# A change to a kernel

A Trainium2 kernel in raw Bass. Each change is traced through the code before it is run; then its result is given, and at the end why.

## The inputs

From the reference program:

~~~python
kernel_name = 'mk_sandwich_d4_jaxref_r8_a27c64'
~~~

The reference program's inputs, by name, type and shape:

~~~text
L0_attn_x: float32 [4, 512, 128]
L0_attn_w_qkv: float32 [384, 128]
L0_attn_w_proj: float32 [128, 128]
L0_attn_b_proj: float32 [128]
L0_attn_rel_bias_table: float32 [32, 16]
L0_ffn_wqkv: float32 [2, 128, 1536]
L0_ffn_q_scale: float32 [2, 64]
L0_ffn_k_scale: float32 [2, 64]
L0_ffn_wo: float32 [2, 512, 128]
L0_ffn_ln_g: float32 [2, 128]
L0_ffn_ln_b: float32 [2, 128]
L0_ffn_w1: float32 [2, 128, 682]
L0_ffn_b1: float32 [2, 682]
L0_ffn_w2: float32 [2, 341, 128]
L0_ffn_b2: float32 [2, 128]
L1_attn_gamma: float32 [128]
L1_attn_beta: float32 [128]
L1_attn_Wqkv: float32 [128, 384]
L1_attn_Wout: float32 [128, 128]
L1_ffn_gate_w: float32 [8, 128]
L1_ffn_gate_b: float32 [8]
L1_ffn_w1: float32 [8, 128, 512]
L1_ffn_b1: float32 [8, 512]
L1_ffn_w3: float32 [8, 128, 512]
L1_ffn_b3: float32 [8, 512]
L1_ffn_w2: float32 [8, 256, 128]
L1_ffn_b2: float32 [8, 128]
L1_ffn_sw1: float32 [128, 512]
L1_ffn_sb1: float32 [512]
L1_ffn_sw3: float32 [128, 512]
L1_ffn_sb3: float32 [512]
L1_ffn_sw2: float32 [256, 128]
L1_ffn_sb2: float32 [128]
L2_attn_w_qkv: float32 [384, 128]
L2_attn_w_proj: float32 [128, 128]
L2_attn_b_proj: float32 [128]
L2_attn_rpe_q_table: float32 [16, 8, 63]
L2_attn_rpe_k_table: float32 [16, 8, 63]
L2_attn_rpe_v_table: float32 [16, 63, 8]
L2_ffn_W1: float32 [8, 512, 128]
L2_ffn_W2: float32 [8, 128, 512]
L2_ffn_Wr: float32 [8, 128]
L3_attn_Wq: float32 [128, 128]
L3_attn_bq: float32 [128]
L3_attn_Wk: float32 [128, 128]
L3_attn_bk: float32 [128]
L3_attn_Wv: float32 [128, 128]
L3_attn_bv: float32 [128]
L3_attn_Wo: float32 [128, 128]
L3_attn_bo: float32 [128]
L3_attn_Wtq: float32 [2, 128]
L3_attn_btq: float32 [2]
L3_attn_Wfq: float32 [128, 2]
L3_attn_bfq: float32 [128]
L3_ffn_W_exp: float32 [128, 512]
L3_ffn_b_exp: float32 [512]
L3_ffn_up_weights: float32 [9, 256, 2, 2]
L3_ffn_up_bias: float32 [512]
L3_ffn_down_weights: float32 [9, 256, 2, 2]
L3_ffn_W_con: float32 [512, 128]
L3_ffn_b_con: float32 [128]
L3_ffn_down_bias: float32 [128]
~~~

## The kernel

This version passes the check below. Parts that the changes do not touch are left out, as marked.

~~~python
from contextlib import ExitStack
import numpy as np
import concourse.bass as bass
from concourse import mybir
F32 = mybir.dt.float32
ALU = mybir.AluOpType
ACT = mybir.ActivationFunctionType
AX = mybir.AxisListType.X
P = 128
D = 128
B = 4
N = 512
NT = N // P
T = B * NT
RING = 2 * NT
LN_EPS = 1e-5
# ... lines 17 to 43 left out
class Chain:
# ... lines 45 to 49 left out
    def wait(self):
        self.eng.wait_ge(self.sem, self.n)
    def link(self, ins):
        self.mark(ins)
        self.wait()
class LayerNorm:
    def __init__(self, s, half, tiles=NT, name="ln"):
# ... lines 57 to 64 left out
    def statistics(self, v, chain, src, n=NT, eps=LN_EPS):
        for t in range(n):
            chain.mark(v.bn_stats(self.stats[:, t, :], src(t)))
        chain.wait()
        for t in range(n):
            chain.mark(v.bn_aggr(self.mv[:, t, :], self.stats[:, t, :]))
        chain.wait()
        v.tensor_scalar(self.veps[:, 0:n], self.mv[:, 0:n, 1], eps, None, ALU.add).then_inc(self.var_ready, 1)
        self.n += 1
    def normalize(self, v, chain, src, dst, n=NT):
        v.wait_ge(self.rstd_ready, self.n)
        for t in range(n):
            chain.mark(v.tensor_scalar(dst(t), src(t), self.mv[:, t, 0:1], self.rstd[:, t:t + 1],
                                       ALU.subtract, ALU.mult))
# ... lines 79 to 83 left out
class RowNorm:
# ... lines 85 to 92 left out
    def statistics(self, v, chain, k, src):
        i = k % 2
        for t in range(NT):
            chain.mark(v.bn_stats(self.stats[:, i, t, :], src(t)))
        chain.wait()
        for t in range(NT):
            chain.mark(v.bn_aggr(self.mv[:, i, t, :], self.stats[:, i, t, :]))
        chain.wait()
        if k >= 2:
            v.wait_ge(self.rstd_ready, k - 1)
        v.tensor_scalar(self.veps[:, i, :], self.mv[:, i, :, 1], LN_EPS, None, ALU.add).then_inc(self.var_ready, 1)
    def normalize(self, v, chain, k, src, dst):
        i = k % 2
        v.wait_ge(self.rstd_ready, k + 1)
        for t in range(NT):
            chain.mark(v.tensor_scalar(dst(t), src(t), self.mv[:, i, t, 0:1], self.rstd[:, i, t:t + 1], ALU.subtract, ALU.mult))
# ... lines 109 to 112 left out
    def pipeline(self, v, chain, src, dst, ready, free=None):
        for b in range(B + 1):
            if b < B:
                self.statistics(v, chain, b, lambda t: src(b, t))
            if b:
# ... lines 118 to 120 left out
                chain.wait()
# ... lines 122 to 166 left out
def l0_attn(nc, xs, c, w, scratch):
# ... lines 168 to 170 left out
    with ExitStack() as ctx:
        s = Stage(nc, ctx, "l0a")
        ln = RowNorm(s, c["half"])
# ... lines 174 to 199 left out
        ps_s = [s.ps(f"ps_s{i}", [P, N]) for i in range(2)]
# ... lines 201 to 211 left out
        with nc.Block() as block:
# ... lines 213 to 263 left out
            def _(v):
# ... lines 265 to 281 left out
                def bias_max(n, j, slot):
# ... lines 283 to 288 left out
                    v.tensor_tensor_reduce(sm[j % 4][:, :], ps_s[j % 2][:, :], tb[slot][:, off:off + N][:, ::-1], -1.0, 3e38,
# ... lines 290 to 300 left out
                def normalize(g, b, h):
                    r, o = rd[:, b % 2, :].unsqueeze(2), ps_q[b % 2].rearrange("p (t w) -> p t w", w=VW)
                    v.wait_ge(m["ot_ps"], g + 1)
                    v.reciprocal(r, o[:, :, HD:HD + 1]).then_inc(m["pool"], 1)
                    v.wait_ge(m["pool"], g + 1)
                    v.tensor_tensor(ao[:, b * NT:(b + 1) * NT, bass.ds(h * HD, HD)], o[:, :, 0:HD],
                                    r.broadcast_to([P, NT, HD]), ALU.mult).then_inc(m["o_done"], 1)
# ... lines 308 to 311 left out
                def late(j, i, first):
# ... lines 313 to 316 left out
                    if e == NT - 1 and not (first and g < 0):
                        normalize(i * (2 * B) + g, g % B, i * 2 + g // B)
# ... lines 319 to 334 left out
                for b in range(B + 1):
                    if b < B:
                        v.wait_ge(m["y_ps"], b + 1)
                        ch.link(v.tensor_tensor(y[:, b % 2, :, :], (ps_x, ps_s[0])[b % 2][:, :].rearrange("p (t d) -> p t d", d=D),
                                                bproj[:, :].unsqueeze(1).broadcast_to([P, NT, D]), ALU.add))
                        v.sem_inc(m["y_ready"], 1)
                        ln.statistics(v, ch, B + b, lambda t: y[:, b % 2, t, :])
                    if b:
                        ln.normalize(v, ch, B + b - 1, lambda t: y[:, (b - 1) % 2, t, :], lambda t: zb[:, (b - 1) % 2, t, :])
                        ch.wait()
                        xb = xs[:, (b - 1) * NT:b * NT, :]
                        ch.mark(v.tensor_tensor(xb, xb, zb[:, (b - 1) % 2, :, :], ALU.add))
                ch.wait()
            @block.scalar
            def _(a):
# ... lines 350 to 354 left out
                for n in range(2 * B):
                    i, b = n // B, n % B
                    a.wait_ge(m["qk_ps"], n + 1)
                    a.activation(parts[:, i, 0, b * N:(b + 1) * N], ps_s[n % 2][:, :], ACT.Copy,
# ... lines 359 to 383 left out
                for b in range(B):
# ... lines 385 to 387 left out
                    a.copy(aoT[:, b % 2, :], (ps_t, ps_s[1])[b % 2][:, :]).then_inc(m["aoT_ready"], 1)
            @block.tensor
            def _(pe):
# ... lines 391 to 407 left out
                for n in range(2 * B):
# ... lines 409 to 411 left out
                    pe.matmul(ps_s[n % 2][:, :], wT[:, i, :], zT[:, b * N:(b + 1) * N], start=True, stop=True).then_inc(m["qk_ps"], 1)
# ... lines 413 to 419 left out
                def scores(n, j, slot):
                    b, it = j // NT % B, j % NT
                    if not (isinstance(n, int) and n < 2):
                        pe.wait_ge(m["sm_ready"], n - 1)
                    else:
                        pe.wait_ge(m["res_ready"], 2 * B)
                    pe.matmul(ps_s[j % 2][:, :], qs[slot][:, b * N + it * P:b * N + (it + 1) * P],
                              ks[slot][:, b * N:(b + 1) * N], start=True, stop=True).then_inc(m["s_ps"], 1)
                def transposes(n, j, half):
                    pe.wait_ge(m["p_ready"], n + 1)
                    if half is not None:
# ... lines 431 to 461 left out
                def turn(i, first):
                    for j in range(2 * UNITS):
                        if j % UNITS == 0:
                            pe.wait_ge(turn_loaded[j // UNITS], i * (16 * LOADS) + 16 * LOADS)
                        scores(i * (2 * UNITS) + j, j, j // UNITS)
# ... lines 467 to 473 left out
                for b in range(B + 1):
                    if b < B:
                        if b >= 2:
                            pe.wait_ge(m["aoT_ready"], b - 1)
                        for t in range(NT):
                            last = pe.transpose((ps_t, ps_s[1])[b % 2][:, tile(t)], ao[:, b * NT + t, :], ident[:, :])
                        last.then_inc(m["at_ps"], 1)
                    if b:
# ... lines 482 to 484 left out
                        for t in range(NT):
                            last = pe.matmul((ps_x, ps_s[0])[(b - 1) % 2][:, tile(t)], aoT[:, (b - 1) % 2, tile(t)], wT[:, 3, :], start=True, stop=True)
# ... lines 487 to 490 left out
F_HEADS, F_HD, F_WIN = 8, 64, 64
# ... lines 492 to 496 left out
F_WINDOWS = N // F_WIN
# ... lines 498 to 501 left out
def rotary_tables():
# ... lines 503 to 507 left out
    scale = base[None, :] ** ((t - N // 2) / (F_WIN // 2))[:, None].astype(np.float64)
# ... lines 509 to 512 left out
def window_mask():
    i, c = np.arange(P)[:, None] % F_WIN, np.arange(P)[None, :]
    inner = (c >= i) & (c <= i + F_WIN)
    first = inner & ((np.arange(P)[:, None] >= F_WIN) | (c >= F_WIN))
    return np.stack([np.where(m, 0.0, NEG) for m in (inner, first)], axis=1).astype(np.float32)
F_SIDE = [
    (-8, 0, "shift", 0), (-8, 0, "q", 0), (-8, 1, "k", 0), (-7, 1, "v", 0),
    (-6, 0, "q", 1), (-6, 1, "k", 1), (-5, 0, "qT", 0), (-5, 0, "kT", 0), (-5, 1, "v", 1),
    (-4, 0, "q", 2), (-4, 1, "k", 2), (-3, 0, "qT", 1), (-3, 0, "kT", 1), (-3, 1, "v", 2),
    (-2, 0, "q", 3), (-2, 1, "k", 3), (-1, 0, "qT", 2), (-1, 0, "kT", 2), (-1, 1, "v", 3),
# ... lines 523 to 532 stand in the diff
    STEPS = LB * F_STEPS
    side, agenda, count = {}, {}, [0, 0]
    for step in range(F_FIRST, STEPS - F_STEPS + F_LAST + 1):
        for part in range(2):
            for offset, at, what, t in F_SIDE:
                lb, off = divmod(step - offset, F_STEPS)
                if off == 0 and at == part and 0 <= lb < LB:
# ... lines 540 to 543 left out
    with ExitStack() as ctx:
        s = Stage(nc, ctx, "l0f")
        ln = LayerNorm(s, c["half"])
# ... lines 547 to 560 left out
        identb = s.sb("identb", [P, P], BF16)
# ... lines 562 to 571 left out
        kT = s.sb("kT", [P, 2, F_PAIRS, F_WIN + N])
        vw = s.sb("vw", [P, 2, F_WINDOWS, F_HEADS, F_VW])
        mx = s.sb("mx", [P, 2, 2, 2])
        sd = s.sb("sd", [P, 2, 2, 2, P])
# ... lines 576 to 579 left out
        ht = s.sb("ht", [P, NT, D])
        hn = s.sb("hn", [P, NT, D])
        hnT = s.sb("hnT", [P, N])
# ... lines 583 to 586 left out
        ps_s = s.ps("ps_s", [P, 2, 512])
# ... lines 588 to 590 left out
        names = ("tab_loaded qkv_loaded loaded consts_ready r_ready side_ps0 side_ps1 side_read0 side_read1 sq_ready ss_ready rn_ready ct_ready st_ready "
                 "sum_ready qk_ready s_ps mx_ready sd_ready t_ps p_ready o_ps rr_ready on_ready wo_ps v_shifted "
# ... lines 593 to 599 left out
        def written(eng, lb, what, t=0):
# ... lines 601 to 603 left out
        def read(ins, lb, what, t=0):
            ins.then_inc(side_read[side[lb, what, t][0]], 1)
        def taken(eng, lb, what, t=0):
            bank, n = side[lb, what, t]
            eng.wait_ge(side_read[bank], n + 1)
# ... lines 609 to 611 left out
        def live(step):
            return 0 <= step < STEPS
        def due(step, offset):
            lb, off = divmod(step - offset, F_STEPS)
            return lb if off == 0 and 0 <= lb < LB else None
# ... lines 617 to 619 left out
        with nc.Block() as block:
            REST = 1 + F_DEPTH * (4 + 3 * len(F_CHUNKS))
            @block.sync
            def _(sp):
# ... lines 624 to 643 left out
                for lb in range(LB):
                    u = lb % 2
                    for t in range(NT):
                        taken(sp, lb, "v", t)
                    if lb == 0:
                        sp.wait_ge(m["zeroed"], 2)
                    sp.dma_start(vw[F_WIN:P, u, 0::2, :, :], vw[0:F_WIN, u, 1::2, :, :]).then_inc(m["v_shifted"], 16)
                    sp.dma_start(vw[0:F_WIN, u, 2::2, :, :], vw[F_WIN:P, u, 1:F_WINDOWS - 1:2, :, :]).then_inc(m["v_shifted"], 16)
            @block.gpsimd
            def _(g):
                g.memset(vw[0:F_WIN, :, 0, :, :], 0.0).then_inc(m["zeroed"], 1)
# ... lines 655 to 658 left out
                for step in steps():
                    for offset, t in F_ROTATE.items():
                        lb = due(step, offset)
                        if lb is None:
                            continue
                        l, n, u = lb // B, lb * NT + t, t % 2
                        taken(g, lb, "q", t)
                        taken(g, lb, "k", t)
# ... lines 667 to 669 left out
                        g.tensor_tensor(by_kind(ct[:, u, :, :]), by_kind(raw[:, u, :, :]),
                                        cs[:, l, :, t, :].unsqueeze(2).broadcast_to([P, 2, 8, F_HD]), ALU.mult).then_inc(m["ct_ready"], 1)
                        if n >= 2:
                            g.wait_ge(m["qk_ready"], n - 1)
                        for e in range(2):
                            last = g.tensor_tensor(by_kind(st[:, u, :, e * H:(e + 1) * H]), by_kind(raw[:, u, :, (1 - e) * H:(2 - e) * H]),
                                                   sn[:, l, :, t, e * H:(e + 1) * H].unsqueeze(2).broadcast_to([P, 2, 8, H]), ALU.mult)
                        last.then_inc(m["st_ready"], 1)
                    for offset, t in F_ROTATE.items():
                        lb = due(step, offset + 1)
                        if lb is None:
                            continue
                        n, u = lb * NT + t, t % 2
                        g.wait_ge(m["ss_ready"], n + 1)
# ... lines 684 to 695 stand in the diff
            def _(v):
                ch = Chain(v, m["dve"])
                ch.mark(v.memset(hT[D // 2:P, 0:1], 0.0))
                ch.mark(v.memset(h1T[D // 2:P, 0:1], 0.0))
                ch.mark(v.memset(kT[:, :, :, 0:F_WIN], 0.0))
                first.pipeline(v, ch, lambda b, t: xs[:, b * NT + t, :], lambda b, t: r[:, b * NT + t, :], m["r_ready"])
                v.wait_ge(m["tab_loaded"], 16 * (2 + 2 * F_DEPTH))
                ch.mark(v.tensor_copy(mask[:, :, :], maskf[:, :, :]))
                ch.mark(v.tensor_copy(identb[:, :], ident[:, :]))
                tabs = rot[:, :, :].rearrange("p a d -> p (a d)")[:, 0:ROT].rearrange("p (i k t d) -> p i k t d", i=2, k=2, d=F_HD)
                for l in range(F_DEPTH):
                    for i in range(2):
                        ch.mark(v.tensor_tensor(cs[:, l, i, :, :], tabs[:, i, 0, :, :],
                                                qks[:, l, i, :].unsqueeze(1).broadcast_to([P, NT, F_HD]), ALU.mult))
                        for e in range(2):
                            ch.mark(v.tensor_tensor(sn[:, l, i, :, e * H:(e + 1) * H], tabs[:, i, 1, :, e * H:(e + 1) * H],
# ... lines 712 to 725 stand in the diff
                            n, k = lb * NT + t, t % 2
                            v.wait_ge(m["rn_ready"], n + 1)
                            v.wait_ge(m["sum_ready"], n + 1)
                            if t >= 2:
                                taken(v, lb, "qT", t - 2)
                                taken(v, lb, "kT", t - 2)
                            elif lb:
                                taken(v, lb - 1, "qT", t + 2)
                                taken(v, lb - 1, "kT", t + 2)
                            v.tensor_tensor(qk[:, k, :, :], st[:, k, :, :], rn[:, k, :].unsqueeze(2).broadcast_to([P, 16, F_HD]),
                                            ALU.mult).then_inc(m["qk_ready"], 1)
                    if live(step):
# ... lines 738 to 744 stand in the diff
                        l, b = lb // B, lb % B
                        rb = r[:, b * NT:(b + 1) * NT, :]
                        ch.link(v.tensor_tensor(rb, rb, b2[:, l, :].unsqueeze(1).broadcast_to([P, NT, D]), ALU.add))
                        bank = written(v, lb, "y")
                        read(v.tensor_tensor(rb, rb, bank[:, :].rearrange("p (t d) -> p t d", d=D), ALU.add), lb, "y")
                        taken(v, lb, "y")
                        v.sem_inc(m["r_ready"], 1)
                    lb = due(step, F_SUM)
                    if lb is not None:
# ... lines 754 to 757 left out
                    for offset, t in F_ROTATE.items():
                        lb = due(step, offset + 1)
                        if lb is not None:
                            n, k = lb * NT + t, t % 2
                            v.wait_ge(m["sq_ready"], n + 1)
                            ch.link(v.tensor_reduce(ss[:, k, :], sq[:, :, :], AX, ALU.add))
                            v.tensor_scalar(ss[:, k, :], ss[:, k, :], 1e-24, None, ALU.max).then_inc(m["ss_ready"], 1)
                    if live(step - 2):
# ... lines 766 to 769 left out
                        v.reciprocal(rr[:, k, :].unsqueeze(2), o[:, :, F_HD:F_VW]).then_inc(m["rr_ready"], 1)
                        v.wait_ge(m["rr_ready"], n + 1)
                        if n // 2 >= 2:
                            taken(v, (n // 2 - 2) // NT, "oT", (n // 2 - 2) % NT)
                        v.tensor_tensor(on[:, n // 2 % 2, hq, :, :], o[:, :, 0:F_HD],
                                        rr[:, k, :].unsqueeze(2).broadcast_to([P, F_GROUP, F_HD]), ALU.mult).then_inc(m["on_ready"], 1)
                    for offset, t in F_ROTATE.items():
                        lb = due(step, offset + 1)
                        if lb is not None:
                            n, k = lb * NT + t, t % 2
# ... lines 780 to 790 stand in the diff
                    for lb, what, t in agenda.get((step, 0), []) + agenda.get((step, 1), []):
                        if what == "a":
                            l, (o, k) = lb // B, F_CHUNKS[t]
                            bank = written(v, lb, "a", t)
# ... lines 795 to 809 stand in the diff
                    a.copy(dst[0:D // 2, :], bank[0:D // 2, :])
                    return a.copy(dst[D // 2:P, 1:N], bank[D // 2:P, 0:N - 1])
                def side_reads(step, part):
                    for lb, what, t in agenda.get((step, part), []):
                        l, n, u = lb // B, lb * NT + t, t % 2
                        if what == "shift":
                            read(shifted(hT, written(a, lb, what)), lb, what)
                        if what in ("q", "k"):
# ... lines 818 to 823 left out
                            if i == 1:
                                taken(a, lb, "q", t)
                                taken(a, lb, "k", t)
# ... lines 827 to 839 left out
                        if what == "kT":
                            bank = written(a, lb, what, t)
                            read(a.copy(kT[:, lb % 2, :, F_WIN + t * P:F_WIN + (t + 1) * P],
# ... lines 843 to 848 left out
                        if what == "rT":
                            read(shifted(h1T, written(a, lb, what)), lb, what)
                        if what == "h":
                            bank = written(a, lb, what)
                            read(a.copy(ht[:, :, :], bank[:, :].rearrange("p (t d) -> p t d", d=D)), lb, what)
                        if what == "hnT":
                            bank = written(a, lb, what)
                            read(a.activation(hnT[:, :], bank[:, :], ACT.Identity, bias=gb[:, l, 1:2], scale=gb[:, l, 0:1]), lb, what)
# ... lines 857 to 866 left out
                for step in steps():
# ... lines 868 to 870 left out
                    if live(step - 1):
# ... lines 872 to 874 left out
            def _(pe):
                def side_work(step, part):
                    for lb, what, t in agenda.get((step, part), []):
# ... lines 878 to 882 left out
                        if what in ("shift", "rT"):
# ... lines 884 to 889 left out
                        if what in ("q", "k", "v"):
                            i = "qkv".index(what)
                            taken(pe, lb, "shift")
# ... lines 893 to 907 left out
                        if what == "h":
                            taken(pe, lb, "rT")
                            for i in range(NT):
                                last = pe.transpose(bank[:, tile(i)], h1T[:, tile(i)], ident[:, :])
                        if what == "hnT":
                            pe.wait_ge(m["hn_ready"], lb + 1)
                            for i in range(NT):
                                last = pe.transpose(bank[:, tile(i)], hn[:, i, :], ident[:, :])
                        if what in ("a", "g"):
                            taken(pe, lb, "hnT")
                            o, k = F_CHUNKS[t]
                            o += F_HID * (what == "g")
                            last = pe.matmul(bank[0:k, :], w1[:, l, o:o + k], hnT[:, :], start=True, stop=True)
                        if what == "y":
                            for q in range(len(F_CHUNKS)):
                                taken(pe, lb, "a", q)
                            for i in range(NT):
                                for q, (o, k) in enumerate(F_CHUNKS):
                                    last = pe.matmul(bank[:, tile(i)], hid[0:k, q, tile(i)], w2[0:k, l, q, :],
                                                     start=(q == 0), stop=(q == len(F_CHUNKS) - 1))
                        last.then_inc(side_ps[num], 1)
                def scores(n):
                    lb, t, hq, u = group(n)
# ... lines 931 to 947 stand in the diff
                def transposes(n):
                    u = n % 2
                    pe.wait_ge(m["sd_ready"], n + 1)
                    if n:
                        pe.wait_ge(m["p_ready"], n)
                    for h in range(F_GROUP):
                        last = pe.transpose(ps_p[:, tile(h)], sd[:, u, h % 2, h // 2, :], ident[:, :])
                    last.then_inc(m["t_ps"], 1)
                def values(n):
# ... lines 957 to 962 left out
                    for h in range(F_GROUP):
                        for k in range(2):
                            last = pe.matmul(ps_o[k * F_WIN:(k + 1) * F_WIN, u, h * F_VW:(h + 1) * F_VW],
                                             pT[:, u, h, k * F_WIN:(k + 1) * F_WIN],
                                             vw[:, lb % 2, 2 * t + k, hq * F_GROUP + h, :], start=True, stop=True)
                    last.then_inc(m["o_ps"], 1)
                def project(n):
                    lb, t = n // NT, n % NT
                    taken(pe, lb, "oT", t)
                    if t == 0 and lb:
                        pe.wait_ge(m["r1_ready"], lb)
                    for a in range(F_PAIRS):
# ... lines 975 to 985 stand in the diff
                    if live(step - 2):
                        values(step - 2)
                    if live(step - 4) and (step - 4) % 2 == 1:
                        project((step - 4) // 2)
                    side_work(step, 1)
L1_HEADS, L1_HD = 16, 8
DENOM_EPS = 1e-6
def l1_attn(nc, xs, c, w):
    with ExitStack() as ctx:
# ... lines 995 to 1013 left out
        ln = LayerNorm(s, c["half"])
# ... lines 1015 to 1027 left out
        with nc.Block() as block:
# ... lines 1029 to 1045 left out
            def _(v):
                ch = Chain(v, dve)
                ch.link(v.memset(va[:, :, :, D:D + 1], 1.0))
                def row_sums(b):
                    norm_x.statistics(v, ch, b, lambda t: xs[:, b * NT + t, :])
                def rows(b):
                    norm_x.normalize(v, ch, b, lambda t: xs[:, b * NT + t, :], lambda t: z[:, b * NT + t, :])
                    ch.wait()
                    norm_z.statistics(v, ch, b, lambda t: z[:, b * NT + t, :])
                def inputs(b):
                    norm_z.normalize(v, ch, b, lambda t: z[:, b * NT + t, :], lambda t: zn[:, b * NT + t, :])
                    ch.wait()
# ... lines 1058 to 1077 left out
                def attention(b):
                    for i in range(2):
                        v.wait_ge(o_ready, 2 * b + i + 1)
                        o, r = ps_o[i], rden[:, 2 * i:2 * i + 2, :]
                        ch.link(v.tensor_scalar(r, o[:, :, D:D + L1_HEADS], DENOM_EPS, None, ALU.add))
                        ch.link(v.reciprocal(r, r))
                        for u in range(2):
                            v.tensor_tensor(
                                on[:, 2 * i + u, :].rearrange("p (h d) -> p h d", d=L1_HD),
                                o[:, u, 0:D].rearrange("p (h d) -> p h d", d=L1_HD),
                                rden[:, 2 * i + u, :].unsqueeze(2).broadcast_to([P, L1_HEADS, L1_HD]),
                                ALU.mult).then_inc(on_ready, 1)
                def residual(b):
                    v.wait_ge(y_ready, b + 1)
                    ch.link(v.tensor_tensor(y[:, b % 2, :, :], ps_y[:, :, :], z[:, b * NT:(b + 1) * NT, :], ALU.add))
                    ln.statistics(v, ch, lambda t: y[:, b % 2, t, :])
                def last_norm(b):
                    ln.normalize(v, ch, lambda t: y[:, b % 2, t, :], lambda t: yn[:, t, :])
                    ch.wait()
                    xb = xs[:, b * NT:(b + 1) * NT, :]
                    ch.link(v.tensor_tensor(xb, xb, yn[:, :, :], ALU.add))
# ... lines 1099 to 1196 left out
class Router:
    def __init__(self, s, c):
# ... lines 1199 to 1205 left out
        self.mx = s.sb("mx", [P, T])
        self.scores = s.sb("scores", [P, T, E])
# ... lines 1208 to 1224 left out
    def tokens(self, v, ch, xs, weights):
        for b in range(B + 1):
            if b < B:
                self.norm.statistics(v, ch, b, lambda t: xs[:, b * NT + t, :])
            if b:
# ... lines 1230 to 1232 left out
                ch.wait()
# ... lines 1234 to 1239 left out
    def route(self, v, ch, ps_gate, gate_b=None, gate_b_loaded=None, normalize=False):
        v.wait_ge(self.logits_ready, 1)
        bc = lambda a: a.unsqueeze(2).broadcast_to([P, T, E])
        sc, mx, sel = self.scores[:, :, :], self.mx[:, :], self.sel[:, :, :]
        ch.link(v.tensor_reduce(mx, ps_gate, AX, ALU.max))
        v.tensor_tensor(sc, ps_gate, bc(mx), ALU.subtract).then_inc(self.shift_ready, 1)
# ... lines 1246 to 1256 left out
        ch.wait()
        for t in range(T):
            ch.mark(v.max_index(self.idx[:, t, :], self.top[:, t, :], ranked[:, t, :]))
        ch.wait()
# ... lines 1261 to 1275 left out
    def exponential(self, a):
        a.wait_ge(self.shift_ready, 1)
        a.activation(self.scores[:, :, :], self.scores[:, :, :], ACT.Exp).then_inc(self.exp_ready, 1)
# ... lines 1279 to 1292 left out
class Finish:
    def __init__(self, v, ch, ln, xs, acc, yn):
        self.v, self.ch, self.ln, self.xs, self.acc, self.yn = v, ch, ln, xs, acc, yn
    def statistics(self, b):
        self.ln.statistics(self.v, self.ch, lambda t: self.acc[:, b * NT + t, :])
    def add(self, b):
        self.ln.normalize(self.v, self.ch, lambda t: self.acc[:, b * NT + t, :], lambda t: self.yn[:, t, :])
        self.ch.wait()
        xb = self.xs[:, b * NT:(b + 1) * NT, :]
# ... lines 1302 to 1311 left out
        ln = LayerNorm(s, c["half"])
# ... lines 1313 to 1594 left out
def l2_ffn(nc, xs, c, w, fold, w3):
    F = w["W1"].shape[1]
    FC = F // P
    with ExitStack() as ctx:
        s = Stage(nc, ctx, "l2f")
        r = Router(s, c)
        ln = LayerNorm(s, c["half"])
# ... lines 1602 to 1616 left out
        sd = [s.sem(f"dnw{i}") for i in range(fold.stages)]
# ... lines 1618 to 1628 left out
        with nc.Block() as block:
            @block.sync
            def _(sp):
# ... lines 1632 to 1640 left out
                for i in range(fold.stages):
# ... lines 1642 to 1644 left out
                    sp.dma_start(dnw[:, j, :], w3["down_weights"][j].rearrange(flat).partition_broadcast(P)).then_inc(sd[j], 16)
# ... lines 1646 to 1650 left out
            def _(g):
# ... lines 1652 to 1657 left out
                for st in range(S):
                    g.wait_ge(su[st], 16)
                    butterfly(g, ch, fold.up[st % 2][:, :], fold.up[(st + 1) % 2][:, :], tmp, upw[:, st, :], st, False)
                    g.wait_ge(sd[S - 1 - st], 16)
# ... lines 1662 to 1844 left out
def l2_attn(nc, xs, c, w, scratch):
# ... lines 1846 to 1848 left out
    with ExitStack() as ctx:
        s = Stage(nc, ctx, "l2a")
        ln = RowNorm(s, c["half"])
# ... lines 1852 to 1864 left out
        ps_s = [s.ps(f"ps_s{i}", [P, 2, N]) for i in range(2)]
# ... lines 1866 to 1892 left out
        with ExitStack() as prep, nc.Block() as block:
# ... lines 1894 to 1959 left out
            def _(g):
# ... lines 1961 to 1966 left out
                for b in range(B):
                    if b == 2:
                        g.wait_ge(m["tab_ready"], 1)
                        g.tensor_tensor(tabq[:, :, :], ext[:, :].unsqueeze(1).broadcast_to([P, HEADS, BAND]),
                                        c["headmask"][:, :].unsqueeze(2).broadcast_to([P, HEADS, BAND]), ALU.mult).then_inc(m["tabq_ready"], 1)
# ... lines 1972 to 1981 left out
            def _(v):
# ... lines 1983 to 1990 left out
                ch.wait()
                ch.mark(v.tensor_scalar(ext[:, GRP:GRP + R_N], rel[:, 0, :], rel[:, 0, last:last + 1], None, ALU.subtract))
                ch.mark(v.tensor_scalar(shifts[:, GRP:GRP + R_N], rel[:, 1, :], rel[:, 1, 0:1], None, ALU.subtract))
                ch.wait()
# ... lines 1995 to 1997 left out
                ch.wait()
                v.sem_inc(m["tab_ready"], 1)
                for b in range(B):
# ... lines 2001 to 2014 left out
                    if b == 0:
# ... lines 2016 to 2022 left out
                        ch.wait()
# ... lines 2024 to 2035 left out
                for b in range(B):
                    rows = slice(b * GRP, (b + 1) * GRP)
                    v.tensor_tensor(rvd[rows, :, :, b * HD:(b + 1) * HD], ps_rv[rows, :, :, :].rearrange("p k d h -> p h k d"),
                                    rvf[rows, 1, :, :].unsqueeze(2).broadcast_to([GRP, HEADS, 3, HD]), ALU.subtract).then_inc(m["rvd_ready"], 1)
# ... lines 2040 to 2152 left out
        with nc.Block() as block:
# ... lines 2154 to 2245 left out
            def _(g):
                def values(h):
# ... lines 2248 to 2251 left out
                    g.tensor_tensor(vs[:, :, :, :], va[:, :, h, :].unsqueeze(1).broadcast_to([P, 2, NB, HD]),
                                    rvf[:, :, h, :].unsqueeze(2).broadcast_to([P, 2, NB, HD]), ALU.add).then_inc(m["vs_ready"], 1)
# ... lines 2254 to 2259 left out
                def expand(h):
# ... lines 2261 to 2263 left out
                    g.tensor_tensor(xk[:, GRP:GRP + T * P].rearrange("p (g c) -> p g c", c=HALF), rawk[h % 2][:, :].unsqueeze(2).broadcast_to([P, T * P // HALF, HALF]),
                                    own_shift.unsqueeze(1).broadcast_to([P, T * P // HALF, HALF]), ALU.mult).then_inc(m["xk_ready"], 1)
                def combine(h):
# ... lines 2267 to 2269 left out
                    g.tensor_tensor(far, far, reached.unsqueeze(1).broadcast_to([P, NB, GRP]), ALU.mult).then_inc(m["added"], 1)
# ... lines 2271 to 2276 left out
                def sums(n):
# ... lines 2278 to 2280 left out
                    g.tensor_tensor(sm[:, n % 4, :, :, :], rs[:, n % 2, :].rearrange("p (g a) -> p a g", a=NT).unsqueeze(3).broadcast_to([P, NT, 2, B]),
                                    of_batch.unsqueeze(1).unsqueeze(1).broadcast_to([P, NT, 2, B]), ALU.mult).then_inc(m["sm_ready"], 1)
# ... lines 2283 to 2301 left out
            def _(v):
                ch = Chain(v, m["dve"])
                ch.n = chained[0]
                def maximum(g):
# ... lines 2306 to 2313 left out
                    for span in spans:
                        u, lo, hi = span or (slice(0, 2), 0, BAND)
                        v.tensor_tensor(ps_s[g % 2][:, u, lo:hi], ps_s[g % 2][:, u, lo:hi], near[:, u, lo:hi], ALU.add).then_inc(m["biased"], 1)
                    v.wait_ge(m["biased"], 10 * h + g % PAIRS + 2 + (g % PAIRS == PAIRS - 1))
                    v.tensor_reduce(nm[:, g % 2, :], ps_s[g % 2][:, :, :], AX, ALU.max, negate=True).then_inc(m["nm_ready"], 1)
# ... lines 2319 to 2330 left out
                def normalize(n):
                    h, half = n // 2, n % 2
                    v.wait_ge(m["u_ps"], n + 1)
                    v.reciprocal(rr[:, n % 2, :], ps_u[:, 2 * GRP:]).then_inc(m["rr_ready"], 1)
                    v.wait_ge(m["rr_ready"], n + 1)
                    v.tensor_tensor(ao[:, :, :].rearrange("p (b t) d -> p b t d", b=B)[:, :, 2 * half:2 * half + 2, h * HD:(h + 1) * HD],
                                    ps_u[:, 0:2 * GRP].rearrange("p (t b d) -> p b t d", t=2, d=HD),
                                    rr[:, n % 2, :].rearrange("p (t b) -> p b t", t=2).unsqueeze(3).broadcast_to([P, B, 2, HD]),
                                    ALU.mult).then_inc(m["o_done"], 1)
# ... lines 2340 to 2349 left out
                for b in range(B + 1):
                    if b < B:
# ... lines 2352 to 2354 left out
                        ch.wait()
                        v.sem_inc(m["y_ready"], 1)
                        ln.statistics(v, ch, B + b, lambda t: y[:, b, tile(t)])
                    if b:
                        ln.normalize(v, ch, B + b - 1, lambda t: y[:, b - 1, tile(t)], lambda t: yn[:, b - 1, tile(t)])
                        ch.wait()
                        xb = xs[:, (b - 1) * NT:b * NT, :]
                        ch.mark(v.tensor_tensor(xb, xb, yn[:, b - 1, :].rearrange("p (t d) -> p t d", d=D), ALU.add))
                ch.wait()
            @block.scalar
            def _(a):
# ... lines 2366 to 2404 left out
                for b in range(B):
                    a.wait_ge(m["at_ps"], b + 1)
                    a.copy(aoT[:, b, :], ps_s[0][:, b % 2, :]).then_inc(m["aoT_ready"], 1)
            @block.tensor
            def _(pe):
# ... lines 2410 to 2426 left out
                def scores(g):
                    h, slot = g // PAIRS, g % 2
                    if g % PAIRS == 0:
                        pe.wait_ge(head_loaded[h % 2], 16 * (HEAD_LOADS * (h // 2 + 1) + 1))
                    if g >= 2:
                        pe.wait_ge(m["p_ready"], 2 * g - 2)
                    r0 = P // 2 * (h % 2)
                    for u in range(2):
                        a = 2 * (g % PAIRS) + u
                        right = GRP * (a - 1) if a else 0
                        for b in range(B):
                            out = ps_s[slot][GRP * b:GRP * (b + 1), u, :]
                            q = qs[r0:r0 + FROWS, b * N + GRP * a:b * N + GRP * (a + 1)]
                            keys = lambda v, lo, hi: ks[r0:r0 + FROWS, v, b * N + lo:b * N + hi]
                            if a == 0:
                                pe.matmul(out[:, 0:GRP], q, keys(0, N - GRP, N), start=True, stop=True)
                                last = pe.matmul(out[:, GRP:N], q, keys(0, 0, N - GRP), start=True, stop=True)
                            else:
                                if right:
                                    pe.matmul(out[:, N - right:N], q, keys(1, 0, right), start=True, stop=True)
                                last = pe.matmul(out[:, 0:N - right], q, keys(0, right, N), start=True, stop=True)
                    last.then_inc(m["s_ps"], 1)
# ... lines 2449 to 2535 left out
def l3_attn(nc, xs, c, w):
# ... lines 2537 to 2540 left out
    with ExitStack() as ctx:
        s = Stage(nc, ctx, "l3a")
        ln = LayerNorm(s, c["half"])
# ... lines 2544 to 2590 left out
        ps_s = [s.ps(f"ps_s{i}", [P, N]) for i in range(2)]
# ... lines 2592 to 2602 left out
        with nc.Block() as block:
# ... lines 2604 to 2649 left out
            def _(v):
                ch = Chain(v, m["dve"])
                def phases(b):
                    tiles = slice(b * NT, (b + 1) * NT)
                    v.wait_ge(m["qp_ps"], b + 1)
                    v.tensor_tensor(qp[:, tiles, :], ps_m[:, 0:2 * NT].rearrange("p (t a) -> p t a", a=2),
                                    btq[:, :].unsqueeze(1).broadcast_to([P, NT, 2]), ALU.add).then_inc(m["qp_ready"], 1)
# ... lines 2657 to 2664 left out
                    v.tensor_tensor(re[:, b, 0:2 * NT].rearrange("p (t a) -> p t a", a=2), qp[:, tiles, :],
                                    rn[:, tiles].unsqueeze(2).broadcast_to([P, NT, 2]), ALU.mult).then_inc(m["re_ready"], 1)
                for b in range(B + 1):
                    if b < B:
                        first.statistics(v, ch, b, lambda t: xs[:, b * NT + t, :])
                    if b:
                        first.normalize(v, ch, b - 1, lambda t: xs[:, (b - 1) * NT + t, :], lambda t: z[:, (b - 1) * NT + t, :])
                        ch.wait()
# ... lines 2673 to 2725 left out
                def residual(b):
                    v.wait_ge(m["y_ps"], b + 1)
                    v.wait_ge(m["phase_added"], b + 1)
                    ch.wait()
# ... lines 2730 to 2733 left out
                    ch.wait()
                    v.sem_inc(m["y_read"], 1)
                    ln.statistics(v, ch, lambda t: y[b % 2][:, t, :])
                def finish(b):
                    ln.normalize(v, ch, lambda t: y[b % 2][:, t, :], lambda t: yn[:, t, :])
                    ch.wait()
                    xb = xs[:, b * NT:(b + 1) * NT, :]
# ... lines 2741 to 2832 left out
            def _(pe):
# ... lines 2834 to 2885 left out
                def scores(b, t):
                    n, L, u = b * NT + t, (t + 1) * P, t % 2
                    if n >= 2:
                        pe.wait_ge(m["sm_ready"], n - 1)
                    pe.matmul(ps_s[u][:, 0:L], qT[:, tile(n)], kT[:, b * N:b * N + L], start=True, stop=True).then_inc(m["s_ps"], 1)
# ... lines 2891 to 2944 left out
def l3_ffn(nc, xs, c, w, fold):
    H, S, HC = fold.width, fold.stages, fold.chunks
    with ExitStack() as ctx:
        s = Stage(nc, ctx, "l3f")
        ln = LayerNorm(s, c["half"])
# ... lines 2950 to 2969 left out
        with nc.Block() as block:
# ... lines 2971 to 2980 left out
            def _(v):
                ch = Chain(v, dve)
                for b in range(B):
# ... lines 2984 to 2991 left out
                    ch.wait()
# ... lines 2993 to 2999 left out
                for b in range(B):
                    v.wait_ge(y_ready, b + 1)
                    v.tensor_tensor(acc[:, b * NT:(b + 1) * NT, :], ps_y[b % 2][:, :, :],
                                    ybias[:, :].unsqueeze(1).broadcast_to([P, NT, D]), ALU.add).then_inc(acc_done, 1)
# ... lines 3004 to 3084 left out
        xs = s.sb("xs", [P, T, D])
# ... lines 3086 to 3092 left out
        last = weights["L3_ffn"]
# ... lines 3094 to 3117 left out
~~~

## The check

Each version is built for the chip and then run in the instruction-level simulator with its race detector on. The run must end, and the outputs must be finite and agree with the reference within bounds. A version can fail by a data race, a semaphore race, a deadlock, NaN or inf, wrong values, a read of memory that it has not written, or a refusal by the build. The simulator fills memory that was never written with NaN and refuses most reads of bytes that still belong to an earlier tile. The race detector takes semaphore waits and drains, with what follows from them, as order. Queue order serves between TensorE's matmuls and transposes, except in the row-tile case below; on another engine it does not order a compute instruction's write after an earlier compute instruction's read, whatever the distance. It also counts as data races, when nothing orders them, two engines on one PSUM bank and 32-partition quadrant, reads included; two matmuls from different row tiles of one tiling mode into one bank and quadrant; and two Pool instructions in which different Q7 cores both read or both write the same 16 partitions, the cores being counted from each operand's start partition. A wait on an engine's compute instruction covers its earlier compute instructions. Most reads of SBUF or PSUM bytes last written under another tensor's name are refused, padding included.

## Change 1, to the kernel above

~~~diff
--- before.py
+++ after.py
@@ -523,10 +523,10 @@
     (1, 0, "qT", 3), (1, 0, "kT", 3),
     (4, 0, "oT", 0), (6, 0, "oT", 1), (8, 0, "oT", 2), (10, 0, "oT", 3),
     (12, 0, "rT", 0), (13, 0, "h", 0), (15, 0, "hnT", 0),
-    (16, 0, "g", 0), (16, 1, "g", 1), (16, 1, "g", 2), (17, 0, "a", 0), (17, 1, "a", 1), (17, 1, "a", 2),
+    (16, 0, "g", 0), (16, 0, "g", 1), (16, 0, "g", 2), (16, 1, "a", 0), (17, 0, "a", 1), (17, 1, "a", 2),
     (19, 1, "y", 0)]
 F_ROTATE = {-8: 0, -6: 1, -4: 2, -2: 3}
-F_SUM, F_MLP_LN, F_OUT, F_FINAL = 11, 14, 20, 21
+F_SUM, F_MLP_STATS, F_MLP_LN, F_OUT, F_FINAL = 11, 13, 14, 20, 21
 F_FIRST, F_LAST = -8, F_FINAL
 def l0_ffn(nc, xs, c, w):
     LB = F_DEPTH * B
@@ -684,12 +684,12 @@
                         if n >= 2:
                             g.wait_ge(m["qk_ready"], n - 1)
                         g.tensor_tensor(rn[:, u, :], ss[:, u, :], c["half"][:, :], ALU.pow).then_inc(m["rn_ready"], 1)
-                    lb = due(step, F_MLP_LN)
-                    if lb is not None:
+                    lb = due(step, F_FINAL)
+                    if lb is not None and lb >= LB - B:
                         ln.powers(g, norms + 1, start=norms)
                         norms += 1
-                    lb = due(step, F_FINAL)
-                    if lb is not None and lb >= LB - B:
+                    lb = due(step, F_MLP_STATS)
+                    if lb is not None:
                         ln.powers(g, norms + 1, start=norms)
                         norms += 1
             @block.vector
@@ -712,14 +712,14 @@
                                                     qks[:, l, i, (1 - e) * H:(2 - e) * H].unsqueeze(1).broadcast_to([P, NT, H]), ALU.mult))
                 ch.wait()
                 v.sem_inc(m["consts_ready"], 1)
-                scored = ps_s[:, :, 0:2 * P].rearrange("p e (a k) -> p e a k", a=2)
+                scored = lambda u: ps_s[:, :, 2 * P * u:2 * P * (u + 1)].rearrange("p e (a k) -> p e a k", a=2)
                 for step in steps():
                     u = step % 2
                     if step == 0:
                         v.wait_ge(m["loaded"], 16 * REST)
                     if live(step):
                         v.wait_ge(m["s_ps"], step + 1)
-                        v.tensor_reduce(mx[:, u, :, :], scored, AX, ALU.max).then_inc(m["mx_ready"], 1)
+                        v.tensor_reduce(mx[:, u, :, :], scored(u), AX, ALU.max).then_inc(m["mx_ready"], 1)
                     for offset, t in F_ROTATE.items():
                         lb = due(step, offset + 2)
                         if lb is not None:
@@ -738,7 +738,7 @@
                         v.wait_ge(m["mx_ready"], step + 1)
                         if step >= 2:
                             v.wait_ge(m["t_ps"], step - 1)
-                        v.tensor_tensor(sd[:, u, :, :, :], scored, mx[:, u, :, :].unsqueeze(3).broadcast_to([P, 2, 2, P]),
+                        v.tensor_tensor(sd[:, u, :, :, :], scored(u), mx[:, u, :, :].unsqueeze(3).broadcast_to([P, 2, 2, P]),
                                         ALU.subtract).then_inc(m["sd_ready"], 1)
                     lb = due(step, F_OUT)
                     if lb is not None:
@@ -780,11 +780,22 @@
                             v.wait_ge(m["ct_ready"], n + 1)
                             v.wait_ge(m["st_ready"], n + 1)
                             v.tensor_tensor(st[:, k, :, :], ct[:, k, :, :], st[:, k, :, :], ALU.add).then_inc(m["sum_ready"], 1)
+                    lb = due(step, F_FINAL)
+                    if lb is not None and lb >= LB - B:
+                        b = lb % B
+                        x = lambda t: r[:, b * NT + t, :]
+                        ln.statistics(v, ch, x)
+                        ln.normalize(v, ch, x, lambda t: hn[:, t, :])
+                        ch.wait()
+                        xb = xs[:, b * NT:(b + 1) * NT, :]
+                        ch.link(v.tensor_tensor(xb, xb, hn[:, :, :], ALU.add))
+                    lb = due(step, F_MLP_STATS)
+                    if lb is not None:
+                        taken(v, lb, "h")
+                        ln.statistics(v, ch, lambda t: ht[:, t, :])
                     lb = due(step, F_MLP_LN)
                     if lb is not None:
-                        taken(v, lb, "h")
                         h = lambda t: ht[:, t, :]
-                        ln.statistics(v, ch, h)
                         ln.normalize(v, ch, h, lambda t: hn[:, t, :])
                         ch.wait()
                         v.sem_inc(m["hn_ready"], 1)
@@ -795,15 +806,6 @@
                             taken(v, lb, "g", t)
                             read(v.scalar_tensor_tensor(out=hid[0:k, t, :], in0=bank[0:k, :], scalar=b1[0:k, l, 0, t:t + 1],
                                                         in1=ge[0:k, t, :], op0=ALU.add, op1=ALU.mult), lb, "a", t)
-                    lb = due(step, F_FINAL)
-                    if lb is not None and lb >= LB - B:
-                        b = lb % B
-                        x = lambda t: r[:, b * NT + t, :]
-                        ln.statistics(v, ch, x)
-                        ln.normalize(v, ch, x, lambda t: hn[:, t, :])
-                        ch.wait()
-                        xb = xs[:, b * NT:(b + 1) * NT, :]
-                        ch.link(v.tensor_tensor(xb, xb, hn[:, :, :], ALU.add))
             @block.scalar
             def _(a):
                 def shifted(dst, bank):
@@ -931,17 +933,17 @@
                     if hq == 0:
                         taken(pe, lb, "qT", t)
                         taken(pe, lb, "kT", t)
-                    if n:
-                        pe.wait_ge(m["sd_ready"], n)
+                    if n >= 2:
+                        pe.wait_ge(m["sd_ready"], n - 1)
                     for e in range(2):
-                        pe.matmul(ps_s[:, e, 0:2 * P].rearrange("p (a k) -> p a k", a=2), identb[:, :],
+                        pe.matmul(ps_s[:, e, 2 * P * u:2 * P * (u + 1)].rearrange("p (a k) -> p a k", a=2), identb[:, :],
                                   mask[:, 0 if t else 1, :].unsqueeze(1).broadcast_to([P, 2, P]), start=True, stop=False)
                     for i in range(2):
                         for e in range(2):
                             half = slice(e * F_HD, (e + 1) * F_HD)
                             for k in range(2):
                                 first = t * P + k * F_WIN
-                                last = pe.matmul(ps_s[k * F_WIN:(k + 1) * F_WIN, e, tile(i)],
+                                last = pe.matmul(ps_s[k * F_WIN:(k + 1) * F_WIN, e, tile(2 * u + i)],
                                                  qT[half, lb % 2, 2 * hq + i, first:first + F_WIN],
                                                  kT[half, lb % 2, 2 * hq + i, first:first + P], start=False, stop=(i == 1))
                     last.then_inc(m["s_ps"], 1)
@@ -975,11 +977,11 @@
                         last = pe.matmul(ps_w[:, tile(t)], oT[:, n % 2, a, :], wo[:, lb // B, a, :], start=(a == 0), stop=(a == F_PAIRS - 1))
                     last.then_inc(m["wo_ps"], 1)
                 for step in steps():
-                    if step == 0:
+                    if step == -1:
                         pe.wait_ge(m["consts_ready"], 1)
                         pe.wait_ge(m["loaded"], 16 * REST)
-                    if live(step):
-                        scores(step)
+                    if live(step + 1):
+                        scores(step + 1)
                     side_work(step, 0)
                     if live(step - 1):
                         transposes(step - 1)
~~~

### Trace

1. The hunks, in order.
 - `F_SIDE`: `g` 1 and 2 move to part 0 of step 16, `a` 0 to (16,1), `a` 1 to (17,0); side banks and their counts are renumbered. `F_MLP_STATS = 13` is new.
 - Pool: the `F_FINAL` `ln.powers` call comes first, and the MLP one moves from step offset 14 to 13.
 - Vector: `scored` becomes `scored(u)`, columns 256u to 256u+255 of `ps_s`; both readers follow.
 - Vector: the `F_FINAL` block moves ahead; `ln.statistics` on `ht` moves to offset 13, with `normalize` left at 14.
 - TensorE: `scores` writes half u of `ps_s`, waits for `sd_ready` at n - 1 instead of n, and runs one step earlier.
 - TensorE: the `consts_ready` and `loaded` waits move to step -1.

2. Side schedule. Does the new order make a cycle? In (16,0) the three `g` run in turn, each followed by a read in the same part's `side_reads` list on ScalarE. `a` 0 follows in (16,1), on the other part's bank if banks go by part (the numbering lines are left out). VectorE reads `a` in `agenda.get((step, 0), []) + agenda.get((step, 1), [])`, so 0 at step 16, then 1 and 2 at step 17. `F_SIDE` order puts `qT` 3 and `kT` 3, offset 1 for a later block, before `a` 1 in (17,0), so those do not wait on VectorE's `a` 1. VectorE reaches that read after its step-17 `o_ps` wait, which TensorE's `values(15)` meets after (17,0) and before (17,1). `y` at (19,1) takes all three chunks. No cycle appears in the printed lines.

3. Norm order on Pool against VectorE. Offsets 21 and 13 are both 5 modulo 8 if `F_STEPS` is 8 (four tiles, two head groups), so `F_FINAL` of block lb and statistics of block lb+1 share a step. Pool issues FINAL's powers first, then the MLP's. VectorE does FINAL statistics and normalize, then MLP statistics. The counts therefore match: FINAL takes one `var_ready`, the MLP the next, and `normalize` waits `rstd_ready` at `self.n`, which has not moved between offsets 13 and 14.

 Is `mv` overwritten between 13 and 14? FINAL comes before the statistics in the step and nothing else calls this `ln` at offset 14, so it holds. `hn` is written by FINAL, read by the `xb` add under `ch.link`, and only then written again at offset 14. `taken(v, lb, "h")` now stands ahead of the statistics, and `h` is produced in (13,0), which TensorE reaches without needing VectorE's end of step 13. These close.

4. The step -1 gate. At step -1 TensorE waits `consts_ready` 1, raised by VectorE before its step loop, and `loaded`, raised by DMAs. Then `scores(0)` takes `qT` 0 and `kT` 0 from offset -5. For tile t, `scores(2t)` runs at step 2t-1: t=1 at 1 against offset -3, t=2 at 3 against -1, t=3 at 5 against 1. All come earlier, so the advance has its data. The last call is at step STEPS-2, `scores(STEPS-1)`; the trip count holds.

5. Bank geometry. `ps_s = s.ps("ps_s", [P, 2, 512])` in the fp32 default gives 2 KiB per e, so each e is one whole bank. Half 0 is bytes 0 to 1023 of that bank and half 1 is bytes 1024 to 2047. The double buffer is thus by columns inside the same two banks, not by banks. `tile(2 * u + i)` reaches columns 0-255 for u=0 and 256-511 for u=1, matching `scored(u)`.

6. Accumulation bits. The mask matmul has `start=True`, which clears the bits of the whole bank. Could it spoil the other half's group? The Trainium skill's PSUM page says only bits are cleared, not data, and a second group opening matters while the first is still accumulating. `scores(n-1)` has issued all its matmuls before `scores(n)` begins, and MATMULs complete in program order, so the finished half keeps its values. Numbers are not harmed this way.

7. Who may touch the bank while VectorE reads? VectorE at step 0: `v.wait_ge(m["s_ps"], step + 1)` is s_ps ≥ 1, then `tensor_reduce(mx, scored(0))` on both banks, all 128 partitions; later the subtract reads `scored(0)` again and raises `sd_ready` to 1.
 TensorE: step -1 issues `scores(0)`, whose last matmul raises s_ps to 1, then its side work. Step 0 issues `scores(1)`: `if n >= 2` is false, so no wait on `sd_ready`. `hq` for n=1 is presumably 1, so no `taken` either. Its mask matmul writes columns 256-511 of banks e=0 and e=1, all four quadrants.
 Could side work between them order the two? Step -1's entries are `qT` 2, `kT` 2 and `v` 3, plus the idle `transposes(-2)`; they precede `scores(1)` but need nothing that VectorE issues after its step-0 reduce. VectorE's `rotate` multiply for tile 2, which feeds `qT` 2, belongs to offset -2 and so comes before the reduce.

8. A middle trip, n=10. TensorE at step 9 waits `sd_ready` ≥ 9, so the subtract of step 8 is done. VectorE's reduce and subtract of step 9 read half 1 under s_ps ≥ 10, already met by `scores(9)`. `scores(10)` writes half 0 of the same banks. `transposes(8)` asks only for `sd_ready` 9 and `p_ready` 8, and `transposes(9)` comes at step 10, after `scores(10)`. So nothing orders the step-9 reads with the n=10 writes. In the old code `pe.wait_ge(m["sd_ready"], n)` put those reads before the writes; that ordering is gone. The last trip, STEPS-1, has the same shape.

9. Do disjoint columns excuse it? The PSUM page states that a different address in the same bank and quadrant still collides, reads by VectorE against TensorE writes included, with wrong data and an error status. The check names two engines on one bank and 32-partition quadrant as a data race, so the pair in step 7 qualifies.

10. Weighing. Schedule, norm counts, input gating and bits closed. The unordered VectorE read of `scored(u)` against the next `scores` matmul in the same bank stands from n=1 and on every later trip, on any schedule, since no wait separates them. The forecast is a PSUM bank conflict reported as a data race.

Verdict before the run: it fails with a data race (chance of passing: 4 in 100).

### Result

The version failed with a data race.

~~~text
PsumBankConflict: PSUM bank conflict (core 0): DVE READ(l0f_ps_s) and the earlier PE WRITE(l0f_ps_s) both use PSUM bank 2, partitions 0-31, and nothing orders them: the earlier instruction is PE instruction #2497 and engine DVE is only synchronized with PE instructions through #2487.
Prior Instruction I-5615 :  PE Matmult out=[dt.float32@l0f_ps_s_set+256:[[1024, 128], [1, 256]]] in=[dt.bfloat16@l0f_mask_set+128:[[256, 128], [0, 2], [1, 128]], dt.bfloat16@l0f_identb_set:[[128, 128], [1, 128]]] start_tensor_calc=True stop_tensor_calc=False tile_size=(128, 128) tile_position=(0, 0) 
Current Instruction I-3237 : DVE TensorReduce wait:S[l0f_s_ps]>=1 out=[dt.float32@l0f_mx_set:[[8, 128], [1, 4]]] in=[dt.float32@l0f_ps_s_set:[[1024, 128], [512, 2], [128, 2], [1, 128]]] op=AluOpType.max axis=AxisListType.X  update:S[l0f_mx_ready]++1
~~~

## Trying a fix

Step 7 found this fault: PE #2497 is the mask matmul of `scores(1)` at column 256, and DVE's `tensor_reduce`, synchronized only through #2487, reads bank 2. Half u needs its own bank, and there the two row tiles `e` need a semaphore between them.

~~~diff
--- before.py
+++ after.py
@@ -589,5 +589,5 @@
         ps_o = s.ps("ps_o", [P, 2, 512])
         ps_w = s.ps("ps_w", [P, N])
-        names = ("tab_loaded qkv_loaded loaded consts_ready r_ready side_ps0 side_ps1 side_read0 side_read1 sq_ready ss_ready rn_ready ct_ready st_ready "
+        names = ("tab_loaded qkv_loaded loaded consts_ready r_ready side_ps0 side_ps1 side_read0 side_read1 sq_ready ss_ready rn_ready ct_ready st_ready s_half "
                  "sum_ready qk_ready s_ps mx_ready sd_ready t_ps p_ready o_ps rr_ready on_ready wo_ps v_shifted "
                  "r1_ready hn_ready zeroed dve")
@@ -713,5 +713,5 @@
                 ch.wait()
                 v.sem_inc(m["consts_ready"], 1)
-                scored = lambda u: ps_s[:, :, 2 * P * u:2 * P * (u + 1)].rearrange("p e (a k) -> p e a k", a=2)
+                scored = lambda u: ps_s[:, u, :].rearrange("p (e a k) -> p e a k", e=2, a=2)
                 for step in steps():
                     u = step % 2
@@ -936,15 +936,17 @@
                     if n >= 2:
                         pe.wait_ge(m["sd_ready"], n - 1)
+                    pe.matmul(ps_s[:, u, :].rearrange("p (a k) -> p a k", a=4), identb[:, :],
+                              mask[:, 0 if t else 1, :].unsqueeze(1).broadcast_to([P, 4, P]), start=True, stop=False)
                     for e in range(2):
-                        pe.matmul(ps_s[:, e, 2 * P * u:2 * P * (u + 1)].rearrange("p (a k) -> p a k", a=2), identb[:, :],
-                                  mask[:, 0 if t else 1, :].unsqueeze(1).broadcast_to([P, 2, P]), start=True, stop=False)
-                    for i in range(2):
-                        for e in range(2):
-                            half = slice(e * F_HD, (e + 1) * F_HD)
+                        half = slice(e * F_HD, (e + 1) * F_HD)
+                        if e == 1:
+                            last.then_inc(m["s_half"], 1)
+                            pe.wait_ge(m["s_half"], n + 1)
+                        for i in range(2):
                             for k in range(2):
                                 first = t * P + k * F_WIN
-                                last = pe.matmul(ps_s[k * F_WIN:(k + 1) * F_WIN, e, tile(2 * u + i)],
+                                last = pe.matmul(ps_s[k * F_WIN:(k + 1) * F_WIN, u, tile(2 * e + i)],
                                                  qT[half, lb % 2, 2 * hq + i, first:first + F_WIN],
-                                                 kT[half, lb % 2, 2 * hq + i, first:first + P], start=False, stop=(i == 1))
+                                                 kT[half, lb % 2, 2 * hq + i, first:first + P], start=False, stop=(e + i == 2))
                     last.then_inc(m["s_ps"], 1)
                 def transposes(n):
~~~

Writes of `scores(n)` and reads of step n - 1 now use different banks, and `sd_ready` at n - 1 guards reuse of bank u. One 512-column mask matmul clears the bits once, before both `e` groups. `s_half` separates the row tiles, and `s_ps` keeps its counts. The PSUM total is unchanged. Risks are the left-out code that builds `m`, likely by splitting `names`, and a second fault in the moved schedule. Passing is likely. Chance of passing: 82 in 100.

The patched version passed the check.

The run confirms the cure in the simulator; the patched version was not run on a chip. The look-ahead and the two halves of `ps_s` stay, now bank by bank. Given up is the freedom of the `e` = 0 and `e` = 1 matmuls to overlap: TensorE waits for its own `s_half` in each group. The guess that `m` takes its keys from `names` held. No hunk was tested alone.

## Why change 1 failed

The deciding rule is in the check's statement and the Trainium skill's PSUM page: two engines on one bank and 32-partition quadrant need an order, reads included. Before the change, `if n:` / `pe.wait_ge(m["sd_ready"], n)` put both reads of the previous step ahead of the next write.

A chip would be harmed where the accesses overlap: the page reports a collision error and wrong data. That was not run here.

The trace in hindsight. The forecast was right. Steps 7 and 9 decided it: step 7 found the unguarded write of `scores(1)`, and step 9 applied the bank and quadrant rule. Step 8's middle trip recounts correctly: `scores(10)` waits for 9, which covers VectorE only through the subtract of step 8.

Step 2 rested on a guess that banks go by part, step 3 on `F_STEPS` being 8, step 5 on an unprinted fp32 default and step 7 on `hq` being "presumably 1". The message's `dt.float32@l0f_ps_s_set` supports the third, and `l0f_mask_set+128`, the mask of tile 0, agrees with the fourth.

The patched version leaves the moved norm statistics, the reordered `g` and `a` entries and the step -1 gate as the change had them, and it passed. The conclusions of steps 2, 3 and 4 held in that run, though it does not show the guesses behind them.

To carry over. When a PSUM tile is double-buffered by columns and the producer's wait is loosened by one trip, check whether both halves lie in one 2 KiB bank; if they do, TensorE's write still needs an order against the other engine's read of the other half wherever the two share a 32-partition quadrant. If the halves move to separate banks instead, check which row tiles then share a bank and quadrant.
